# A change to a kernel

A Trainium2 kernel in Tile for eight cores. Each change is traced through the code before it is run; then its result is given, and at the end why.

## The reference

~~~python
import numpy as np
import jax
import jax.numpy as jnp
def _softmax(x, axis=-1):
    return jax.nn.softmax(x, axis=axis)
def _gelu(x):
    return jax.nn.gelu(x, approximate=True)
def _silu(x):
    return jax.nn.silu(x)
def _sigmoid(x):
    return jax.nn.sigmoid(x)
def _layernorm(x, axis=-1, eps=1e-5):
    m = jnp.mean(x, axis=axis, keepdims=True)
    v = jnp.var(x, axis=axis, keepdims=True)
    return (x - m) / jnp.sqrt(v + eps)
def _scatter_add(tgt, idx, src, axis=0):
    return tgt.at[idx].add(src)
def _segment_sum(src, seg, n):
    return jax.ops.segment_sum(src, seg, n)
kernel_name = 'mk_conv_seq_d1_conv_nhwc512_e2e14b'
def setup_float32(seed: int = 0):
    np.random.seed(seed)
    _w = jnp.asarray
    def _rec_inputs():
        import jax
        import jax.numpy as jnp
        _gk = jax.random.key(0)
        x = 7.22e-05 + 1 * jax.random.normal(jax.random.fold_in(_gk, 1), (16, 32, 32, 512), jnp.float32)
        return x
    x = _rec_inputs()
    def _L0_conv_setup():
        import jax, jax.numpy as jnp
        import numpy as np
        GROUPS = 32
        EPS = 0.001
        def group_norm(x, gamma, beta):
            B, H, W, C = x.shape
            g = GROUPS
            xg = x.reshape(B, H, W, g, C // g)
            mean = jnp.mean(xg, axis=(1, 2, 4), keepdims=True)
            var = jnp.var(xg, axis=(1, 2, 4), keepdims=True)
            xn = (xg - mean) * jax.lax.rsqrt(var + EPS)
            xn = xn.reshape(B, H, W, C)
            return xn * gamma + beta
        key = jax.random.key(0)
        ks = jax.random.split(key, 8)
        B, H, W, C = (16, 32, 32, 512)
        s = C ** (-0.5)
        return {'x': jax.random.normal(ks[0], (B, H, W, C), jnp.float32), 'gamma': jnp.ones((C,), jnp.float32), 'beta': jnp.zeros((C,), jnp.float32), 'wq': jax.random.normal(ks[1], (C, C), jnp.float32) * s, 'bq': jnp.zeros((C,), jnp.float32), 'wk': jax.random.normal(ks[2], (C, C), jnp.float32) * s, 'bk': jnp.zeros((C,), jnp.float32), 'wv': jax.random.normal(ks[3], (C, C), jnp.float32) * s, 'bv': jnp.zeros((C,), jnp.float32), 'wp': jax.random.normal(ks[4], (C, C), jnp.float32) * s, 'bp': jnp.zeros((C,), jnp.float32), 'index': 0}
    _L0_conv_all = _L0_conv_setup()
    _L0_conv_in = {k: v for k, v in _L0_conv_all.items() if k in ('gamma', 'beta', 'wq', 'bq', 'wk', 'bk', 'wv', 'bv', 'wp', 'bp', )}
    del _L0_conv_all
    return {
        "x": x,
        "L0_conv_gamma": _L0_conv_in["gamma"],
        "L0_conv_beta": _L0_conv_in["beta"],
        "L0_conv_wq": _L0_conv_in["wq"],
        "L0_conv_bq": _L0_conv_in["bq"],
        "L0_conv_wk": _L0_conv_in["wk"],
        "L0_conv_bk": _L0_conv_in["bk"],
        "L0_conv_wv": _L0_conv_in["wv"],
        "L0_conv_bv": _L0_conv_in["bv"],
        "L0_conv_wp": _L0_conv_in["wp"],
        "L0_conv_bp": _L0_conv_in["bp"],
    }
def reference_float32(x, L0_conv_gamma, L0_conv_beta, L0_conv_wq, L0_conv_bq, L0_conv_wk, L0_conv_bk, L0_conv_wv, L0_conv_bv, L0_conv_wp, L0_conv_bp):
    import jax
    import jax.numpy as jnp
    def _L0_conv_ref(x, gamma, beta, wq, bq, wk, bk, wv, bv, wp, bp, index):
        import jax, jax.numpy as jnp
        import numpy as np
        GROUPS = 32
        EPS = 0.001
        def group_norm(x, gamma, beta):
            B, H, W, C = x.shape
            g = GROUPS
            xg = x.reshape(B, H, W, g, C // g)
            mean = jnp.mean(xg, axis=(1, 2, 4), keepdims=True)
            var = jnp.var(xg, axis=(1, 2, 4), keepdims=True)
            xn = (xg - mean) * jax.lax.rsqrt(var + EPS)
            xn = xn.reshape(B, H, W, C)
            return xn * gamma + beta
        B, H, W, C = x.shape
        N = H * W
        residual = x
        xn = group_norm(x, gamma, beta)
        xf = xn.reshape(B, N, C)
        q = xf @ wq + bq
        k = xf @ wk + bk
        v = xf @ wv + bv
        scores = jnp.einsum('bnc,bmc->bnm', q, k) * C ** (-0.5)
        attn = jax.nn.softmax(scores, axis=-1)
        out = jnp.einsum('bnm,bmc->bnc', attn, v)
        out = out @ wp + bp
        return out.reshape(B, H, W, C) + residual
    def _gn(v, G=32, eps=1e-5):
        B_, H_, W_, C_ = v.shape
        g = v.reshape(B_, H_, W_, G, C_ // G)
        m = jnp.mean(g, axis=(1, 2, 4), keepdims=True)
        s = jnp.var(g, axis=(1, 2, 4), keepdims=True)
        return ((g - m) / jnp.sqrt(s + eps)).reshape(v.shape)
    def _ln_c(v, eps=1e-6):
        m = jnp.mean(v, axis=-1, keepdims=True)
        s = jnp.var(v, axis=-1, keepdims=True)
        return (v - m) / jnp.sqrt(s + eps)
    def _ln_t(v, eps=1e-5):
        m = jnp.mean(v, axis=-1, keepdims=True)
        s = jnp.var(v, axis=-1, keepdims=True)
        return (v - m) / jnp.sqrt(s + eps)
    def _to_tokens(v):
        B_, H_, W_, C_ = v.shape
        return v.reshape(B_, H_ * W_, C_)
    def _from_tokens(t, like):
        return t.reshape(like.shape)
    x = _L0_conv_ref(x, L0_conv_gamma, L0_conv_beta, L0_conv_wq, L0_conv_bq, L0_conv_wk, L0_conv_bk, L0_conv_wv, L0_conv_bv, L0_conv_wp, L0_conv_bp, 0)
    return x
_drawn_inputs = setup_float32
def setup_float32(seed=0):
    import zlib
    import numpy as np
    out = dict(_drawn_inputs(seed))
    spreads = {'L0_conv_gamma': (1.0, 0.2),
     'L0_conv_beta': (0.0, 0.1),
     'L0_conv_bq': (0.0, 0.8),
     'L0_conv_bk': (0.0, 0.8),
     'L0_conv_bv': (0.0, 0.1),
     'L0_conv_bp': (0.0, 0.1)}
    factors = {}
    for name, (base, spread) in spreads.items():
        noise = np.random.default_rng([zlib.crc32(name.encode()), seed]).standard_normal(out[name].shape)
        drawn = base * np.exp(spread * noise) if base else spread * noise
        out[name] = jnp.asarray(drawn.astype(out[name].dtype))
    for name, factor in factors.items():
        out[name] = (out[name] * factor).astype(out[name].dtype)
    return out
def setup_inputs():
    return {k: jnp.asarray(v).astype(jnp.bfloat16) for k, v in setup_float32(0).items()}
def reference(**inputs):
    out = reference_float32(**{k: v.astype(jnp.float32) for k, v in inputs.items()})
    return jax.tree.map(lambda v: v.astype(jnp.bfloat16), out)
~~~

## The kernel

This version passes the check below.

~~~python
import numpy as np
import concourse.bass as bass
import concourse.tile as tile
from concourse import mybir
from concourse.libnrt import (
    PhysicalAddress,
    get_dma_mask_from_physical,
    logical_to_physical_core_id,
)
BF = mybir.dt.bfloat16
F32 = mybir.dt.float32
ACTF = mybir.ActivationFunctionType
OP = mybir.AluOpType
N_CORES = 8
NB = 2
N = 1024
C = 512
KT = 4
NT = 8
EPS = 0.001
def input_shard_spec():
    return {"x": (("core_a", "core_b", "hbm"), None, None, None)}
def kernel(tc, ins, outs):
    nc = tc.nc
    x = ins["x"].rearrange("b h w c -> b (h w) c")
    out = outs[0].rearrange("b h w c -> b (h w) c")
    PE = nc.tensor
    V = nc.vector
    S = nc.scalar
    G = nc.gpsimd
    with (
        tc.tile_pool(name="const", bufs=1) as cp,
        tc.tile_pool(name="big", bufs=1) as bp,
        tc.tile_pool(name="recv", bufs=1) as rp,
        tc.tile_pool(name="work", bufs=2) as wp_,
        tc.tile_pool(name="small", bufs=4) as sp,
        tc.tile_pool(name="psA", bufs=3, space=bass.MemoryType.PSUM) as psA,
        tc.tile_pool(name="psT", bufs=2, space=bass.MemoryType.PSUM) as psT,
        tc.tile_pool(name="psO", bufs=2, space=bass.MemoryType.PSUM) as psO,
        tc.tile_pool(name="psS", bufs=1, space=bass.MemoryType.PSUM) as psS,
        tc.tile_pool(name="wstage", bufs=1) as ws,
    ):
        ident_d = nc.inline_tensor(np.eye(128, dtype=np.float32), name="ident_c")
        grp = np.kron(np.eye(8), np.full((16, 16), 1.0 / 16)).astype(np.float32)
        grp_d = nc.inline_tensor(grp, name="grp_c")
        ident_f = cp.tile([128, 128], F32, name="ident_f")
        ident = cp.tile([128, 128], BF, name="ident")
        grpm = cp.tile([128, 128], F32, name="grpm")
        nc.scalar.dma_start(ident_f[:], ident_d[:])
        nc.scalar.dma_start(grpm[:], grp_d[:])
        V.tensor_copy(ident[:], ident_f[:])
        ones_f = cp.tile([128, 1], F32, name="ones_f")
        V.memset(ones_f[:], 1.0)
        negh = cp.tile([128, 1], F32, name="negh")
        V.memset(negh[:], -0.5)
        x_sb = [bp.tile([128, NT, C], BF, name=f"x_sb{b}") for b in range(NB)]
        def load_x(b):
            src = x[b].rearrange("(p j) c -> p j c", j=NT)
            for h in range(2):
                nc.sync.dma_start(x_sb[b][:, 4 * h : 4 * h + 4], src[:, 4 * h : 4 * h + 4])
        load_x(0)
        raw = {}
        for w in ("wq", "wk", "wv", "wp"):
            raw[w] = ws.tile([128, KT, C], BF, name=f"raw_{w}")
            nc.scalar.dma_start(
                raw[w][:], ins[f"L0_conv_{w}"].rearrange("(k p) d -> p k d", p=128)
            )
        vecs = {}
        for v in ("gamma", "beta", "bq", "bv"):
            vecs[v] = cp.tile([128, KT], BF, name=f"vec_{v}")
            nc.gpsimd.dma_start(
                vecs[v][:], ins[f"L0_conv_{v}"].rearrange("(k p) -> p k", p=128)
            )
        bp_b = cp.tile([128, C], BF, name="bp_b")
        nc.gpsimd.dma_start(
            bp_b[:], ins["L0_conv_bp"].rearrange("(o c) -> o c", o=1).broadcast_to([128, C])
        )
        load_x(1)
        gam_f = cp.tile([128, KT], F32, name="gam_f")
        bet_f = cp.tile([128, KT], F32, name="bet_f")
        V.tensor_copy(gam_f[:], vecs["gamma"][:])
        V.tensor_copy(bet_f[:], vecs["beta"][:])
        xnT = [bp.tile([128, KT, N], BF, name=f"xnT{b}") for b in range(NB)]
        def norm(b):
            for ct in range(KT):
                pt = psT.tile([128, N], BF, name="pt")
                for j in range(NT):
                    PE.transpose(
                        pt[:, j * 128 : (j + 1) * 128],
                        x_sb[b][:, j, ct * 128 : (ct + 1) * 128],
                        ident[:],
                    )
                st = sp.tile([128, 2, 6], F32, name="st")
                for h in range(2):
                    V.bn_stats(st[:, h], pt[:, h * 512 : (h + 1) * 512])
                mv = sp.tile([128, 2], F32, name="mv")
                V.bn_aggr(mv[:], st[:])
                me = sp.tile([128, 2], F32, name="me")
                V.tensor_copy(me[:, 0:1], mv[:, 0:1])
                V.scalar_tensor_tensor(
                    me[:, 1:2], mv[:, 0:1], mv[:, 0:1], mv[:, 1:2], OP.mult, OP.add
                )
                pg = psS.tile([128, 2], F32, name="pg")
                PE.matmul(pg[:], grpm[:], me[:], start=True, stop=True)
                gm = sp.tile([128, 2], F32, name="gm")
                V.tensor_copy(gm[:], pg[:])
                nv = sp.tile([128, 1], F32, name="nv")
                V.scalar_tensor_tensor(
                    nv[:], gm[:, 0:1], gm[:, 0:1], gm[:, 1:2], OP.mult, OP.subtract
                )
                ve = sp.tile([128, 1], F32, name="ve")
                V.tensor_scalar(ve[:], nv[:], -1.0, EPS, OP.mult, OP.add)
                rs = sp.tile([128, 1], F32, name="rs")
                G.tensor_tensor(rs[:], ve[:], negh[:], OP.pow)
                sc = sp.tile([128, 1], F32, name="sc")
                V.tensor_tensor(sc[:], rs[:], gam_f[:, ct : ct + 1], OP.mult)
                nb = sp.tile([128, 1], F32, name="nb")
                V.tensor_tensor(nb[:], gm[:, 0:1], sc[:], OP.mult)
                V.tensor_tensor(nb[:], bet_f[:, ct : ct + 1], nb[:], OP.subtract)
                V.tensor_scalar(xnT[b][:, ct], pt[:], sc[:], nb[:], OP.mult, OP.add)
        norm(0)
        wT = {}
        for w in ("wk", "wq", "wv"):
            wT[w] = ws.tile([128, KT, C], BF, name=f"T_{w}")
            for dt_ in range(KT):
                pt = psA.tile([128, C], BF, name="pa")
                for ct in range(KT):
                    PE.transpose(
                        pt[:, ct * 128 : (ct + 1) * 128],
                        raw[w][:, ct, dt_ * 128 : (dt_ + 1) * 128],
                        ident[:],
                    )
                S.copy(wT[w][:, dt_], pt[:])
        A = cp.tile([128, KT, C], BF, name="A")
        M = cp.tile([128, KT, C], BF, name="M")
        for dst, l, r in ((A, wT["wq"], wT["wk"]), (M, wT["wv"], raw["wp"])):
            for ct in range(KT):
                pa = psA.tile([128, C], F32, name="pa")
                for k in range(KT):
                    PE.matmul(
                        pa[:], l[:, k, ct * 128 : (ct + 1) * 128], r[:, k],
                        start=(k == 0), stop=(k == KT - 1),
                    )
                S.copy(dst[:, ct], pa[:])
        u = cp.tile([128, KT], F32, name="u")
        pu = psS.tile([128, KT], F32, name="pg")
        for ct in range(KT):
            for k in range(KT):
                PE.matmul(
                    pu[:, ct : ct + 1], wT["wk"][:, k, ct * 128 : (ct + 1) * 128],
                    vecs["bq"][:, k : k + 1], start=(k == 0), stop=(k == KT - 1),
                )
        V.tensor_copy(u[:], pu[:])
        bvb = ws.tile([128, KT, 128], BF, name="bvb")
        for k in range(KT):
            V.tensor_copy(bvb[:, k], vecs["bv"][:, k : k + 1].broadcast_to([128, 128]))
        pc = psA.tile([128, C], F32, name="pa")
        for k in range(KT):
            PE.matmul(pc[:], bvb[:, k], raw["wp"][:, k], start=(k == 0), stop=(k == KT - 1))
        crow = cp.tile([128, C], F32, name="crow")
        V.tensor_tensor(crow[:], pc[:], bp_b[:], OP.add)
        norm(1)
        groups = [list(range(N_CORES))]
        CH = 2
        NCH = NT // CH
        recv = [rp.tile([128, N_CORES - 1, CH, C], BF, name=f"recv{i}") for i in range(NCH)]
        scale = float(C) ** -0.5
        def project(b):
            tT = wp_.tile([128, KT, N], BF, name="tT", bufs=1)
            for ct in range(KT):
                for h in range(2):
                    pa = psA.tile([128, 512], F32, name="pa")
                    for k in range(KT):
                        PE.matmul(
                            pa[:], A[:, k, ct * 128 : (ct + 1) * 128],
                            xnT[b][:, k, h * 512 : (h + 1) * 512],
                            start=(k == 0), stop=(k == KT - 1),
                        )
                    S.activation(
                        tT[:, ct, h * 512 : (h + 1) * 512], pa[:], ACTF.Identity,
                        bias=u[:, ct : ct + 1],
                    )
            vv = wp_.tile([128, NT, C], BF, name="vv", bufs=1)
            for m in range(NT):
                pa = psA.tile([128, 512], F32, name="pa")
                for k in range(KT):
                    PE.matmul(
                        pa[:], xnT[b][:, k, m * 128 : (m + 1) * 128], M[:, k],
                        start=(k == 0), stop=(k == KT - 1),
                    )
                V.tensor_tensor(vv[:, m], pa[:], crow[:], OP.add)
            return tT, vv
        def scores(b, blk, tT):
            PT = wp_.tile([128, NT, 512], BF, name="PT")
            acc = wp_.tile([128, 512], F32, name="acc")
            for m in range(NT):
                pa = psA.tile([128, 512], F32, name="pa")
                for k in range(KT):
                    PE.matmul(
                        pa[:], xnT[b][:, k, m * 128 : (m + 1) * 128],
                        tT[:, k, blk * 512 : (blk + 1) * 512],
                        start=(k == 0), stop=(k == KT - 1),
                    )
                S.activation(PT[:, m], pa[:], ACTF.Exp, scale=scale)
                if m == 1:
                    V.tensor_tensor(acc[:], PT[:, 0], PT[:, 1], OP.add)
                elif m > 1:
                    V.tensor_tensor(acc[:], acc[:], PT[:, m], OP.add)
            pl = psS.tile([128, 4], F32, name="pg")
            for i in range(4):
                PE.matmul(
                    pl[:, i : i + 1], acc[:, i * 128 : (i + 1) * 128], ones_f[:],
                    start=True, stop=True,
                )
            rl = sp.tile([128, 4], F32, name="rl")
            V.reciprocal(rl[:], pl[:])
            return PT, rl
        def pv(b, blk, PT, rl, vv, send):
            for i in range(4):
                j = blk * 4 + i
                if j % CH == 0:
                    stage = wp_.tile([128, CH, C], BF, name="stage")
                po = psO.tile([128, C], F32, name="po")
                for m in range(NT):
                    PE.matmul(
                        po[:], PT[:, m, i * 128 : (i + 1) * 128], vv[:, m],
                        start=(m == 0), stop=(m == NT - 1),
                    )
                V.scalar_tensor_tensor(
                    stage[:, j % CH], po[:], rl[:, i : i + 1], x_sb[b][:, j],
                    OP.mult, OP.add,
                )
                if j % CH == CH - 1:
                    send(j // CH, stage)
        out_v = out.rearrange("(r b) (p j) c -> b p r j c", b=NB, j=NT)
        for b in range(NB):
            tT, vv = project(b)
            with tc.collective(
                replica_groups=groups, shared_outs=[r[:] for r in recv], sems=NCH, alternate_barrier_sems=True,
            ) as cc:
                def send(ch, stage):
                    js = slice(ch * CH, (ch + 1) * CH)
                    for arm in tc.SwitchCoreId(
                        [mybir.EngineType.Pool, mybir.EngineType.SP], n=512
                    ):
                        rank = arm.logical % N_CORES
                        base = arm.logical - rank
                        root = PhysicalAddress.from_phys(
                            logical_to_physical_core_id(base, arm.node_id_4, trn_type="TRN2")
                        )
                        if rank == 0:
                            inc = 0
                            for r in range(1, N_CORES):
                                src = logical_to_physical_core_id(
                                    base + r, arm.node_id_4, trn_type="TRN2"
                                )
                                inc += get_dma_mask_from_physical(src, root.phys).bit_count()
                            nc.sync.dma_start(out_v[b, :, 0, js], stage[:])
                            cc.wait_entry_barrier(synchronizes=[])
                            cc.wait_inc(cc.sems[ch], inc, acquire=[recv[ch][:]])
                            nc.sync.dma_start(out_v[b, :, 1:, js], recv[ch][:])
                        else:
                            mask = get_dma_mask_from_physical(arm.pa.phys, root.phys)
                            cc.remote_dma(
                                recv[ch][:, rank - 1], stage[:], remote_sem=cc.sems[ch],
                                pid=root.pnc, routing_id=root.rid, dma_engine_mask=mask,
                            )
                for blk in range(2):
                    PT, rl = scores(b, blk, tT)
                    pv(b, blk, PT, rl, vv, send)
~~~

## The check

Each version is built for the chip and then run in the instruction-level simulator with its race detector on. The run must end, and the outputs must be finite and agree with the reference within bounds. A version can fail by a data race, a semaphore race, a deadlock, NaN or inf, wrong values, a read of memory that it has not written, or a refusal by the build. The simulator fills memory that was never written with NaN and refuses most reads of bytes that still belong to an earlier tile. Tile gives a tile its slot at its first write; tiles of one tag take their slots in the order in which the code first writes them, while other ready work may be reordered; a deadlock over slots is found when the kernel is built.

## Change 1, to the kernel above

~~~diff
--- before.py
+++ after.py
@@ -1,3 +1,4 @@
+import ml_dtypes
 import numpy as np
 import concourse.bass as bass
 import concourse.tile as tile
@@ -11,6 +12,7 @@
 F32 = mybir.dt.float32
 ACTF = mybir.ActivationFunctionType
 OP = mybir.AluOpType
+ENG = mybir.EngineType
 N_CORES = 8
 NB = 2
 N = 1024
@@ -18,187 +20,242 @@
 KT = 4
 NT = 8
 EPS = 0.001
+QB = 256
+NQ = N // QB
+HC = C // 2
+PAY = HC + 4
 def input_shard_spec():
-    return {"x": (("core_a", "core_b", "hbm"), None, None, None)}
+    row4 = (("core_a", "core_b"), None)
+    return {
+        "x": (("core_a", "core_b", "hbm"), None, None, None),
+        "L0_conv_wq": row4,
+        "L0_conv_wv": row4,
+        "L0_conv_wk": ("hbm", None),
+        "L0_conv_wp": (None, "hbm"),
+        "L0_conv_bp": ("hbm",),
+    }
 def kernel(tc, ins, outs):
     nc = tc.nc
     x = ins["x"].rearrange("b h w c -> b (h w) c")
     out = outs[0].rearrange("b h w c -> b (h w) c")
+    out_v = out.rearrange("(r b) (p j) c -> b p r j c", b=NB, j=NT)
     PE = nc.tensor
     V = nc.vector
     S = nc.scalar
     G = nc.gpsimd
+    groups = [list(range(N_CORES))]
+    scale = float(C) ** -0.5
     with (
         tc.tile_pool(name="const", bufs=1) as cp,
         tc.tile_pool(name="big", bufs=1) as bp,
         tc.tile_pool(name="recv", bufs=1) as rp,
-        tc.tile_pool(name="work", bufs=2) as wp_,
-        tc.tile_pool(name="small", bufs=4) as sp,
+        tc.tile_pool(name="work", bufs=2) as wk_,
+        tc.tile_pool(name="small", bufs=2) as sp,
         tc.tile_pool(name="psA", bufs=3, space=bass.MemoryType.PSUM) as psA,
         tc.tile_pool(name="psT", bufs=2, space=bass.MemoryType.PSUM) as psT,
         tc.tile_pool(name="psO", bufs=2, space=bass.MemoryType.PSUM) as psO,
         tc.tile_pool(name="psS", bufs=1, space=bass.MemoryType.PSUM) as psS,
-        tc.tile_pool(name="wstage", bufs=1) as ws,
+        tc.manual_schedule(engines={ENG.PE}),
     ):
-        ident_d = nc.inline_tensor(np.eye(128, dtype=np.float32), name="ident_c")
-        grp = np.kron(np.eye(8), np.full((16, 16), 1.0 / 16)).astype(np.float32)
-        grp_d = nc.inline_tensor(grp, name="grp_c")
+        ident = cp.tile([128, 128], BF, name="ident")
         ident_f = cp.tile([128, 128], F32, name="ident_f")
-        ident = cp.tile([128, 128], BF, name="ident")
         grpm = cp.tile([128, 128], F32, name="grpm")
-        nc.scalar.dma_start(ident_f[:], ident_d[:])
-        nc.scalar.dma_start(grpm[:], grp_d[:])
-        V.tensor_copy(ident[:], ident_f[:])
+        ident_d = nc.inline_tensor(np.eye(128).astype(ml_dtypes.bfloat16), name="ident_c")
+        identf_d = nc.inline_tensor(np.eye(128, dtype=np.float32), name="identf_c")
+        grp_d = nc.inline_tensor(
+            np.kron(np.eye(8), np.full((16, 16), 1.0 / 16)).astype(np.float32), name="grp_c"
+        )
+        wq_sh = cp.tile([128, C], BF, name="wq_sh")
+        wk_sh = cp.tile([128, 2, C], BF, name="wk_sh")
+        wv_sh = cp.tile([128, C], BF, name="wv_sh")
+        wp_sh = cp.tile([128, KT, HC], BF, name="wp_sh")
+        x_sb = [bp.tile([128, NT, C], BF, name=f"x_sb{b}") for b in range(NB)]
+        x_src = [x[b].rearrange("(p j) c -> p j c", j=NT) for b in range(NB)]
+        nc.scalar.dma_start(ident[:], ident_d[:])
+        nc.sync.dma_start(wk_sh[:], ins["L0_conv_wk"].rearrange("(i p) d -> p i d", p=128))
+        nc.sync.dma_start(wq_sh[:], ins["L0_conv_wq"][:, :])
+        for q in range(4):
+            nc.sync.dma_start(x_sb[0][:, 2 * q : 2 * q + 2], x_src[0][:, 2 * q : 2 * q + 2])
+        nc.sync.dma_start(wv_sh[:], ins["L0_conv_wv"][:, :])
+        nc.sync.dma_start(wp_sh[:], ins["L0_conv_wp"].rearrange("(k p) d -> p k d", p=128))
+        for q in range(2):
+            nc.sync.dma_start(x_sb[1][:, 4 * q : 4 * q + 4], x_src[1][:, 4 * q : 4 * q + 4])
+        vecs = {}
+        for v, n in (("bq", KT), ("gamma", KT), ("beta", KT), ("bv", KT), ("bp", 2)):
+            vecs[v] = cp.tile([128, n], BF, name=f"vec_{v}")
+        nc.gpsimd.dma_start(vecs["bq"][:], ins["L0_conv_bq"].rearrange("(k p) -> p k", p=128))
+        nc.gpsimd.dma_start(grpm[:], grp_d[:])
+        for v in ("gamma", "beta", "bv", "bp"):
+            nc.gpsimd.dma_start(vecs[v][:], ins[f"L0_conv_{v}"].rearrange("(k p) -> p k", p=128))
+        nc.scalar.dma_start(ident_f[:], identf_d[:])
         ones_f = cp.tile([128, 1], F32, name="ones_f")
         V.memset(ones_f[:], 1.0)
-        negh = cp.tile([128, 1], F32, name="negh")
+        ones_b = cp.tile([128, 1], BF, name="ones_b")
+        V.memset(ones_b[:], 1.0)
+        negh = cp.tile([128, KT], F32, name="negh")
         V.memset(negh[:], -0.5)
-        x_sb = [bp.tile([128, NT, C], BF, name=f"x_sb{b}") for b in range(NB)]
-        def load_x(b):
-            src = x[b].rearrange("(p j) c -> p j c", j=NT)
-            for h in range(2):
-                nc.sync.dma_start(x_sb[b][:, 4 * h : 4 * h + 4], src[:, 4 * h : 4 * h + 4])
-        load_x(0)
-        raw = {}
-        for w in ("wq", "wk", "wv", "wp"):
-            raw[w] = ws.tile([128, KT, C], BF, name=f"raw_{w}")
-            nc.scalar.dma_start(
-                raw[w][:], ins[f"L0_conv_{w}"].rearrange("(k p) d -> p k d", p=128)
-            )
-        vecs = {}
-        for v in ("gamma", "beta", "bq", "bv"):
-            vecs[v] = cp.tile([128, KT], BF, name=f"vec_{v}")
-            nc.gpsimd.dma_start(
-                vecs[v][:], ins[f"L0_conv_{v}"].rearrange("(k p) -> p k", p=128)
-            )
-        bp_b = cp.tile([128, C], BF, name="bp_b")
-        nc.gpsimd.dma_start(
-            bp_b[:], ins["L0_conv_bp"].rearrange("(o c) -> o c", o=1).broadcast_to([128, C])
-        )
-        load_x(1)
+        payA = cp.tile([128, PAY], BF, name="payA")
+        payM = cp.tile([128, PAY], BF, name="payM")
+        GA = cp.tile([128, N_CORES, PAY], BF, name="GA")
+        GM = cp.tile([128, N_CORES, PAY], BF, name="GM")
+        wqT = cp.tile([128, KT, 128], BF, name="wqT")
+        wkT = cp.tile([128, KT, HC], BF, name="wkT")
+        wvT = cp.tile([128, KT, 128], BF, name="wvT")
+        def tr128(dst, src):
+            pt = psA.tile([128, KT, 128], BF, name="pa")
+            for k in range(KT):
+                PE.transpose(pt[:, k], src[:, k * 128 : (k + 1) * 128], ident[:])
+            S.copy(dst, pt[:])
+        def product(pay, lT, r):
+            pa = psA.tile([128, HC], F32, name="pa")
+            for k in range(KT):
+                PE.matmul(pa[:], lT[:, k], r[:, k], start=(k == 0), stop=(k == KT - 1))
+            V.tensor_copy(pay[:, :HC], pa[:])
+        def vec_product(w, v):
+            pu = psS.tile([128, 2], F32, name="pg")
+            for i in range(2):
+                for k in range(KT):
+                    PE.matmul(
+                        pu[:, i : i + 1], w[:, k, i * 128 : (i + 1) * 128],
+                        v[:, k : k + 1], start=(k == 0), stop=(k == KT - 1),
+                    )
+            return pu
+        for i in range(2):
+            tr128(wkT[:, :, i * 128 : (i + 1) * 128], wk_sh[:, i])
+        tr128(wqT[:], wq_sh[:])
+        product(payA, wqT, wkT)
+        pu = vec_product(wkT, vecs["bq"])
+        V.tensor_copy(payA[:, HC:].bitcast(F32), pu[:])
+        xT = [bp.tile([128, KT, N], BF, name=f"xT{b}") for b in range(NB)]
+        xnT = [bp.tile([128, KT, N], BF, name=f"xnT{b}") for b in range(NB)]
+        def transpose_x(b, q):
+            pt = psT.tile([128, KT, 2, 128], BF, name="pt")
+            for jj in range(2):
+                for ct in range(KT):
+                    PE.transpose(
+                        pt[:, ct, jj], x_sb[b][:, 2 * q + jj, ct * 128 : (ct + 1) * 128], ident[:]
+                    )
+            S.copy(
+                xT[b][:, :, q * 256 : (q + 1) * 256],
+                pt[:].rearrange("p k j n -> p k (j n)"),
+            )
+        gram = psO.tile([128, KT, 128], F32, name="po")
+        sums = psO.tile([128, KT], F32, name="po")
+        for q in range(4):
+            transpose_x(0, q)
+            for j in (2 * q, 2 * q + 1):
+                for ct in range(KT):
+                    blk = x_sb[0][:, j, ct * 128 : (ct + 1) * 128]
+                    PE.matmul(gram[:, ct], blk, blk, start=(j == 0 and ct == 0),
+                              stop=(j == NT - 1), skip_group_check=True)
+                    PE.matmul(sums[:, ct : ct + 1], blk, ones_b[:],
+                              start=(j == 0 and ct == 0), stop=(j == NT - 1),
+                              skip_group_check=True)
+        me0 = sp.tile([128, 2, KT], F32, name="me")
+        junk = sp.tile([128, 128], F32, name="junk", bufs=1)
+        for ct in range(KT):
+            V.scalar_tensor_tensor(
+                junk[:], gram[:, ct], 1.0 / N, ident_f[:], OP.mult, OP.mult,
+                accum_out=me0[:, 1, ct : ct + 1],
+            )
+        V.tensor_scalar(me0[:, 0], sums[:], 1.0 / N, None, OP.mult)
         gam_f = cp.tile([128, KT], F32, name="gam_f")
         bet_f = cp.tile([128, KT], F32, name="bet_f")
+        def finish_norm(b, me):
+            pg = psS.tile([128, 2, KT], F32, name="pg")
+            PE.matmul(pg[:], grpm[:], me[:], start=True, stop=True)
+            gm = sp.tile([128, 2, KT], F32, name="gm")
+            V.tensor_copy(gm[:], pg[:])
+            m2 = sp.tile([128, KT], F32, name="m2")
+            V.tensor_tensor(m2[:], gm[:, 0], gm[:, 0], OP.mult)
+            ve = sp.tile([128, KT], F32, name="ve")
+            V.scalar_tensor_tensor(ve[:], gm[:, 1], EPS, m2[:], OP.add, OP.subtract)
+            rs = sp.tile([128, KT], F32, name="rs")
+            G.tensor_tensor(rs[:], ve[:], negh[:], OP.pow)
+            sc = sp.tile([128, KT], F32, name="sc")
+            V.tensor_tensor(sc[:], rs[:], gam_f[:], OP.mult)
+            nb = sp.tile([128, KT], F32, name="nb")
+            V.tensor_tensor(nb[:], gm[:, 0], sc[:], OP.mult)
+            V.tensor_tensor(nb[:], bet_f[:], nb[:], OP.subtract)
+            for ct in range(KT):
+                V.tensor_scalar(
+                    xnT[b][:, ct], xT[b][:, ct], sc[:, ct : ct + 1], nb[:, ct : ct + 1],
+                    OP.mult, OP.add,
+                )
         V.tensor_copy(gam_f[:], vecs["gamma"][:])
         V.tensor_copy(bet_f[:], vecs["beta"][:])
-        xnT = [bp.tile([128, KT, N], BF, name=f"xnT{b}") for b in range(NB)]
-        def norm(b):
+        finish_norm(0, me0)
+        tr128(wvT[:], wv_sh[:])
+        product(payM, wvT, wp_sh)
+        pc = vec_product(wp_sh, vecs["bv"])
+        bp_f = cp.tile([128, 2], F32, name="bp_f")
+        V.tensor_copy(bp_f[:], vecs["bp"][:])
+        V.tensor_tensor(payM[:, HC:].bitcast(F32), pc[:], bp_f[:], OP.add)
+        with tc.collective(
+            replica_groups=groups, shared_outs=[GA[:], GM[:]], sems=2,
+            alternate_barrier_sems=True,
+        ) as cc:
+            incA = cc.remote_dma_broadcast_einops(
+                GA[:], payA[:], remote_sem=cc.sems[0], repeat="R p f -> S p R f"
+            )
+            incM = cc.remote_dma_broadcast_einops(
+                GM[:], payM[:], remote_sem=cc.sems[1], repeat="R p f -> S p R f"
+            )
+            cc.wait_inc(cc.sems[0], incA, acquire=[GA[:]])
+            cc.wait_inc(cc.sems[1], incM, acquire=[GM[:]])
+        for q in range(4):
+            transpose_x(1, q)
+        crow = cp.tile([128, C], F32, name="crow")
+        def make_crow():
+            cb = cp.tile([128, KT, 128], F32, name="cb")
+            pcr = psA.tile([128, C], F32, name="pa")
             for ct in range(KT):
-                pt = psT.tile([128, N], BF, name="pt")
-                for j in range(NT):
-                    PE.transpose(
-                        pt[:, j * 128 : (j + 1) * 128],
-                        x_sb[b][:, j, ct * 128 : (ct + 1) * 128],
-                        ident[:],
-                    )
-                st = sp.tile([128, 2, 6], F32, name="st")
-                for h in range(2):
-                    V.bn_stats(st[:, h], pt[:, h * 512 : (h + 1) * 512])
-                mv = sp.tile([128, 2], F32, name="mv")
-                V.bn_aggr(mv[:], st[:])
-                me = sp.tile([128, 2], F32, name="me")
-                V.tensor_copy(me[:, 0:1], mv[:, 0:1])
-                V.scalar_tensor_tensor(
-                    me[:, 1:2], mv[:, 0:1], mv[:, 0:1], mv[:, 1:2], OP.mult, OP.add
-                )
-                pg = psS.tile([128, 2], F32, name="pg")
-                PE.matmul(pg[:], grpm[:], me[:], start=True, stop=True)
-                gm = sp.tile([128, 2], F32, name="gm")
-                V.tensor_copy(gm[:], pg[:])
-                nv = sp.tile([128, 1], F32, name="nv")
-                V.scalar_tensor_tensor(
-                    nv[:], gm[:, 0:1], gm[:, 0:1], gm[:, 1:2], OP.mult, OP.subtract
-                )
-                ve = sp.tile([128, 1], F32, name="ve")
-                V.tensor_scalar(ve[:], nv[:], -1.0, EPS, OP.mult, OP.add)
-                rs = sp.tile([128, 1], F32, name="rs")
-                G.tensor_tensor(rs[:], ve[:], negh[:], OP.pow)
-                sc = sp.tile([128, 1], F32, name="sc")
-                V.tensor_tensor(sc[:], rs[:], gam_f[:, ct : ct + 1], OP.mult)
-                nb = sp.tile([128, 1], F32, name="nb")
-                V.tensor_tensor(nb[:], gm[:, 0:1], sc[:], OP.mult)
-                V.tensor_tensor(nb[:], bet_f[:, ct : ct + 1], nb[:], OP.subtract)
-                V.tensor_scalar(xnT[b][:, ct], pt[:], sc[:], nb[:], OP.mult, OP.add)
-        norm(0)
-        wT = {}
-        for w in ("wk", "wq", "wv"):
-            wT[w] = ws.tile([128, KT, C], BF, name=f"T_{w}")
-            for dt_ in range(KT):
-                pt = psA.tile([128, C], BF, name="pa")
+                src = GM[:, ct // 2, HC + 2 * (ct % 2) : HC + 2 * (ct % 2) + 2].bitcast(F32)
+                V.tensor_copy(cb[:, ct], src.broadcast_to([128, 128]))
+            for ct in range(KT):
+                PE.matmul(pcr[:, ct * 128 : (ct + 1) * 128], cb[:, ct], ident_f[:],
+                          start=True, stop=True)
+            V.tensor_copy(crow[:], pcr[:])
+        def project_t(b):
+            tT = wk_.tile([128, KT, N], BF, name="tT")
+            for h in range(2):
                 for ct in range(KT):
-                    PE.transpose(
-                        pt[:, ct * 128 : (ct + 1) * 128],
-                        raw[w][:, ct, dt_ * 128 : (dt_ + 1) * 128],
-                        ident[:],
-                    )
-                S.copy(wT[w][:, dt_], pt[:])
-        A = cp.tile([128, KT, C], BF, name="A")
-        M = cp.tile([128, KT, C], BF, name="M")
-        for dst, l, r in ((A, wT["wq"], wT["wk"]), (M, wT["wv"], raw["wp"])):
-            for ct in range(KT):
-                pa = psA.tile([128, C], F32, name="pa")
-                for k in range(KT):
-                    PE.matmul(
-                        pa[:], l[:, k, ct * 128 : (ct + 1) * 128], r[:, k],
-                        start=(k == 0), stop=(k == KT - 1),
-                    )
-                S.copy(dst[:, ct], pa[:])
-        u = cp.tile([128, KT], F32, name="u")
-        pu = psS.tile([128, KT], F32, name="pg")
-        for ct in range(KT):
-            for k in range(KT):
-                PE.matmul(
-                    pu[:, ct : ct + 1], wT["wk"][:, k, ct * 128 : (ct + 1) * 128],
-                    vecs["bq"][:, k : k + 1], start=(k == 0), stop=(k == KT - 1),
-                )
-        V.tensor_copy(u[:], pu[:])
-        bvb = ws.tile([128, KT, 128], BF, name="bvb")
-        for k in range(KT):
-            V.tensor_copy(bvb[:, k], vecs["bv"][:, k : k + 1].broadcast_to([128, 128]))
-        pc = psA.tile([128, C], F32, name="pa")
-        for k in range(KT):
-            PE.matmul(pc[:], bvb[:, k], raw["wp"][:, k], start=(k == 0), stop=(k == KT - 1))
-        crow = cp.tile([128, C], F32, name="crow")
-        V.tensor_tensor(crow[:], pc[:], bp_b[:], OP.add)
-        norm(1)
-        groups = [list(range(N_CORES))]
-        CH = 2
-        NCH = NT // CH
-        recv = [rp.tile([128, N_CORES - 1, CH, C], BF, name=f"recv{i}") for i in range(NCH)]
-        scale = float(C) ** -0.5
-        def project(b):
-            tT = wp_.tile([128, KT, N], BF, name="tT", bufs=1)
-            for ct in range(KT):
-                for h in range(2):
                     pa = psA.tile([128, 512], F32, name="pa")
                     for k in range(KT):
                         PE.matmul(
-                            pa[:], A[:, k, ct * 128 : (ct + 1) * 128],
+                            pa[:], GA[:, 2 * k + ct // 2, (ct % 2) * 128 : (ct % 2) * 128 + 128],
                             xnT[b][:, k, h * 512 : (h + 1) * 512],
                             start=(k == 0), stop=(k == KT - 1),
                         )
+                    u = GA[:, ct // 2, HC + 2 * (ct % 2) : HC + 2 * (ct % 2) + 2].bitcast(F32)
                     S.activation(
-                        tT[:, ct, h * 512 : (h + 1) * 512], pa[:], ACTF.Identity,
-                        bias=u[:, ct : ct + 1],
-                    )
-            vv = wp_.tile([128, NT, C], BF, name="vv", bufs=1)
+                        tT[:, ct, h * 512 : (h + 1) * 512], pa[:], ACTF.Identity, bias=u
+                    )
+            return tT
+        def project_v(b):
+            vv = wk_.tile([128, NT, C], BF, name="vv")
             for m in range(NT):
                 pa = psA.tile([128, 512], F32, name="pa")
                 for k in range(KT):
                     PE.matmul(
-                        pa[:], xnT[b][:, k, m * 128 : (m + 1) * 128], M[:, k],
+                        pa[:].rearrange("p (h c) -> p h c", h=2),
+                        xnT[b][:, k, m * 128 : (m + 1) * 128],
+                        GM[:, 2 * k : 2 * k + 2, :HC],
                         start=(k == 0), stop=(k == KT - 1),
                     )
                 V.tensor_tensor(vv[:, m], pa[:], crow[:], OP.add)
-            return tT, vv
-        def scores(b, blk, tT):
-            PT = wp_.tile([128, NT, 512], BF, name="PT")
-            acc = wp_.tile([128, 512], F32, name="acc")
+            return vv
+        l_all = cp.tile([128, NB * NT], F32, name="l_all")
+        rl = cp.tile([128, NB * NT], F32, name="rl")
+        def scores(b, q, tT):
+            PT = wk_.tile([128, NT, QB], BF, name="PT", bufs=3)
+            acc = wk_.tile([128, QB], F32, name="acc")
             for m in range(NT):
-                pa = psA.tile([128, 512], F32, name="pa")
+                pa = psA.tile([128, QB], F32, name="pa")
                 for k in range(KT):
                     PE.matmul(
                         pa[:], xnT[b][:, k, m * 128 : (m + 1) * 128],
-                        tT[:, k, blk * 512 : (blk + 1) * 512],
+                        tT[:, k, q * QB : (q + 1) * QB],
                         start=(k == 0), stop=(k == KT - 1),
                     )
                 S.activation(PT[:, m], pa[:], ACTF.Exp, scale=scale)
@@ -206,65 +263,121 @@
                     V.tensor_tensor(acc[:], PT[:, 0], PT[:, 1], OP.add)
                 elif m > 1:
                     V.tensor_tensor(acc[:], acc[:], PT[:, m], OP.add)
-            pl = psS.tile([128, 4], F32, name="pg")
-            for i in range(4):
+            return PT, acc
+        stages = {}
+        def pv(b, q, i, PT, acc, vv, send, ch):
+            j = q * 2 + i
+            js, n = ch
+            if i == 0:
+                pl = psS.tile([128, 2], F32, name="pg")
+                for ii in range(2):
+                    PE.matmul(
+                        pl[:, ii : ii + 1], acc[:, ii * 128 : (ii + 1) * 128], ones_f[:],
+                        start=True, stop=True,
+                    )
+                V.tensor_copy(l_all[:, b * NT + j : b * NT + j + 2], pl[:])
+                V.reciprocal(
+                    rl[:, b * NT + j : b * NT + j + 2], l_all[:, b * NT + j : b * NT + j + 2]
+                )
+            if j == js:
+                stages["t"] = wk_.tile([128, 2, C], BF, name="stage", bufs=3)
+            stage = stages["t"]
+            po = psO.tile([128, C], F32, name="po")
+            for m in range(NT):
                 PE.matmul(
-                    pl[:, i : i + 1], acc[:, i * 128 : (i + 1) * 128], ones_f[:],
-                    start=True, stop=True,
+                    po[:], PT[:, m, i * 128 : (i + 1) * 128], vv[:, m],
+                    start=(m == 0), stop=(m == NT - 1),
                 )
-            rl = sp.tile([128, 4], F32, name="rl")
-            V.reciprocal(rl[:], pl[:])
-            return PT, rl
-        def pv(b, blk, PT, rl, vv, send):
-            for i in range(4):
-                j = blk * 4 + i
-                if j % CH == 0:
-                    stage = wp_.tile([128, CH, C], BF, name="stage")
-                po = psO.tile([128, C], F32, name="po")
-                for m in range(NT):
-                    PE.matmul(
-                        po[:], PT[:, m, i * 128 : (i + 1) * 128], vv[:, m],
-                        start=(m == 0), stop=(m == NT - 1),
-                    )
-                V.scalar_tensor_tensor(
-                    stage[:, j % CH], po[:], rl[:, i : i + 1], x_sb[b][:, j],
-                    OP.mult, OP.add,
-                )
-                if j % CH == CH - 1:
-                    send(j // CH, stage)
-        out_v = out.rearrange("(r b) (p j) c -> b p r j c", b=NB, j=NT)
+            V.scalar_tensor_tensor(
+                stage[:, j - js], po[:], rl[:, b * NT + j : b * NT + j + 1], x_sb[b][:, j],
+                OP.mult, OP.add,
+            )
+            if j == js + n - 1:
+                send(js, n, stage)
+        recv = [rp.tile([128, N_CORES - 1, 2, C], BF, name=f"recv{i}") for i in range(NT // 2)]
+        def sender(cc, b, slot_of):
+            def send(js, n, stage):
+                ch = slot_of[js]
+                dst = recv[js // 2]
+                lo = js % 2
+                for arm in tc.SwitchCoreId([ENG.Pool, ENG.SP], n=512):
+                    rank = arm.logical % N_CORES
+                    base = arm.logical - rank
+                    root = PhysicalAddress.from_phys(
+                        logical_to_physical_core_id(base, arm.node_id_4, trn_type="TRN2")
+                    )
+                    if rank == 0:
+                        inc = 0
+                        for r in range(1, N_CORES):
+                            src = logical_to_physical_core_id(
+                                base + r, arm.node_id_4, trn_type="TRN2"
+                            )
+                            inc += get_dma_mask_from_physical(src, root.phys).bit_count()
+                        nc.sync.dma_start(out_v[b, :, 0, js : js + n], stage[:, :n])
+                        cc.wait_entry_barrier(synchronizes=[])
+                        cc.wait_inc(cc.sems[ch], inc, acquire=[dst[:, :, lo : lo + n]])
+                        nc.sync.dma_start(out_v[b, :, 1:, js : js + n], dst[:, :, lo : lo + n])
+                    else:
+                        mask = get_dma_mask_from_physical(arm.pa.phys, root.phys)
+                        cc.remote_dma(
+                            dst[:, rank - 1, lo : lo + n], stage[:, :n], remote_sem=cc.sems[ch],
+                            pid=root.pnc, routing_id=root.rid, dma_engine_mask=mask,
+                        )
+            return send
+        def chunks(b):
+            sizes = [2, 2, 2, 2] if b == 0 else [2, 2, 2, 1, 1]
+            starts = np.cumsum([0] + sizes[:-1]).tolist()
+            return {j: (s, n) for s, n in zip(starts, sizes) for j in range(s, s + n)}, {
+                s: i for i, s in enumerate(starts)
+            }
+        tT = {0: project_t(0)}
+        blocks = {}
+        def sc(b, q):
+            blocks[b, q] = scores(b, q, tT[b])
+        sc(0, 0)
+        make_crow()
+        vv = {0: project_v(0)}
+        me1 = sp.tile([128, 2, KT], F32, name="me")
+        for ct in range(KT):
+            st = sp.tile([128, 2, 6], F32, name="st")
+            for h in range(2):
+                V.bn_stats(st[:, h], xT[1][:, ct, h * 512 : (h + 1) * 512])
+            mv = sp.tile([128, 2], F32, name="mv")
+            V.bn_aggr(mv[:], st[:])
+            V.tensor_copy(me1[:, 0, ct : ct + 1], mv[:, 0:1])
+            V.scalar_tensor_tensor(
+                me1[:, 1, ct : ct + 1], mv[:, 0:1], mv[:, 0:1], mv[:, 1:2], OP.mult, OP.add
+            )
         for b in range(NB):
-            tT, vv = project(b)
+            ch_of, slot_of = chunks(b)
             with tc.collective(
-                replica_groups=groups, shared_outs=[r[:] for r in recv], sems=NCH, alternate_barrier_sems=True,
+                replica_groups=groups, shared_outs=[r[:] for r in recv], sems=len(slot_of),
+                alternate_barrier_sems=True,
             ) as cc:
-                def send(ch, stage):
-                    js = slice(ch * CH, (ch + 1) * CH)
-                    for arm in tc.SwitchCoreId(
-                        [mybir.EngineType.Pool, mybir.EngineType.SP], n=512
-                    ):
-                        rank = arm.logical % N_CORES
-                        base = arm.logical - rank
-                        root = PhysicalAddress.from_phys(
-                            logical_to_physical_core_id(base, arm.node_id_4, trn_type="TRN2")
-                        )
-                        if rank == 0:
-                            inc = 0
-                            for r in range(1, N_CORES):
-                                src = logical_to_physical_core_id(
-                                    base + r, arm.node_id_4, trn_type="TRN2"
-                                )
-                                inc += get_dma_mask_from_physical(src, root.phys).bit_count()
-                            nc.sync.dma_start(out_v[b, :, 0, js], stage[:])
-                            cc.wait_entry_barrier(synchronizes=[])
-                            cc.wait_inc(cc.sems[ch], inc, acquire=[recv[ch][:]])
-                            nc.sync.dma_start(out_v[b, :, 1:, js], recv[ch][:])
-                        else:
-                            mask = get_dma_mask_from_physical(arm.pa.phys, root.phys)
-                            cc.remote_dma(
-                                recv[ch][:, rank - 1], stage[:], remote_sem=cc.sems[ch],
-                                pid=root.pnc, routing_id=root.rid, dma_engine_mask=mask,
-                            )
-                for blk in range(2):
-                    PT, rl = scores(b, blk, tT)
-                    pv(b, blk, PT, rl, vv, send)
+                send = sender(cc, b, slot_of)
+                def out_tile(q, i):
+                    PT, acc = blocks[b, q]
+                    pv(b, q, i, PT, acc, vv[b], send, ch_of[2 * q + i])
+                sc(b, 1)
+                out_tile(0, 0)
+                out_tile(0, 1)
+                sc(b, 2)
+                if b == 0:
+                    finish_norm(1, me1)
+                out_tile(1, 0)
+                out_tile(1, 1)
+                if b == 0:
+                    sc(b, 3)
+                    out_tile(2, 0)
+                    out_tile(2, 1)
+                    tT[1] = project_t(1)
+                    out_tile(3, 0)
+                    out_tile(3, 1)
+                    sc(1, 0)
+                    vv[1] = project_v(1)
+                else:
+                    out_tile(2, 0)
+                    sc(b, 3)
+                    out_tile(2, 1)
+                    out_tile(3, 0)
+                    out_tile(3, 1)
~~~

### Trace

1. Hunks in order.
 - Imports add `ml_dtypes` and `ENG`; constants QB=256, NQ=4, HC=256, PAY=260.
 - The shard spec now splits wq and wv rows in 4, wk rows in 2, wp columns in 2, and bp in 2.
 - Pools: `ws` goes, `sp` has 2 buffers, and PE is under `manual_schedule`.
 - Loads fill `wq_sh`, `wk_sh`, `wv_sh`, `wp_sh`, the vectors and the two identities.
 - Each core forms one block of A and of M in `payA` and `payM`; a new collective fills `GA` and `GM`.
 - The batch 0 norm takes its sums from PE (`gram`, `sums`, tag `po`); batch 1 keeps bn_stats, now on `xT`.
 - `make_crow`, `project_t` and `project_v` read the gathered tiles.
 - Scores run in four blocks of 256; tags `PT` (3), `acc` (2), `stage` (3), `tT` and `vv` (2).
 - The sends use chunks of 2, and of 2,2,2,1,1 for batch 1, with 4 and 5 semaphores.

2. Are the weight blocks the right ones? `wq_sh` is [128, 512], `wk_sh` holds 256 rows as [128, 2, 512]. `tr128` puts d on partitions: `wqT[d, k, row]`, `wkT[d, k, row]`. `product(payA, wqT, wkT)` gives sum over d of wq[c,d]·wk[c',d], a [128, 256] block. For x, `out_v` fixes rank as core_a, core_b, hbm with hbm fastest, so rank 2k+h holds row block k and column half h. The read `GA[:, 2 * k + ct // 2, (ct % 2) * 128 : ...]` for k=3, ct=2 takes rank 7, columns 0..127, which is A[384.., 256..]. The index matches. For M, `GM[:, 2 * k : 2 * k + 2, :HC]` is [128, 2, 256], and the output view `p (h c)` has the same shape in one 2 KiB bank.

3. Are the four trailing bf16 columns legal as fp32? `payA[:, HC:].bitcast(F32)` starts at byte 512 and covers 8 bytes, two fp32. In `GA` a rank row is 520 bytes, so the starts are 520r+512 and 520r+516, multiples of 4. For ct=3 the bias is rank 1, second value: hbm=1, i=1, row 384 of u. `vec_product(wkT, bq)` sums wk[row,d]·bq[d], as the old u did. `vec_product(wp_sh, bv)` plus `bp_f` gives the column half of c. Columns 0..255 come from `product` and 256..259 from these writes, so the whole payload is written before it is sent.

4. `vec_product` starts a second group in the bank for i=1. That clears bits but leaves data, as the Trainium skill's PSUM page states, and column 0 has already finished its four matmuls. The `pl` pair and the four `pcr` matmuls each start and stop at once in separate columns, so none loses a partial sum.

5. Does `gram` lose partial sums? The tile is 4·128·4 = 2048 bytes, one bank; `sums` holds the other `po` slot. `start=(j == 0 and ct == 0)` clears once. At j=0, ct=1 the bits of columns 128..255 are clear, so the matmul overwrites; at j=1, ct=0 bits are set and it adds; the last is j=7, ct=3. This is the one-start idiom of the same page, with disjoint columns and PE in program order. The same holds for the four columns of `sums`.

6. The diagonal is taken by `scalar_tensor_tensor(junk, gram[:, ct], 1.0 / N, ident_f, mult, mult, accum_out=...)`: one PSUM input and one SBUF input, fp32 throughout. The question is whether the accumulator adds. The ALU page speaks of an accumulator read, but the builder's choice of operation is not printed. Adding is the natural meaning of a statistic of this form; it stays a small risk.

7. `finish_norm`: `pg` is [128, 2, 4] from `me` of the same shape; `ve = (E[x²] + EPS) - mean²`; pow −0.5 on GpSimd with SBUF operands only. `nb = beta - mean·sc`. `gam_f` and `bet_f` are written just before the first call. Batch 1 writes all of `me1[:, 0]` and `me1[:, 1]` by ct. The local `sc` tile does not clash with the later function `sc`.

8. Token order: `transpose_x` places jj and n as q·256 + jj·128 + n, so column block j holds x_sb's j. A score block q, part i, is j = 2q+i, and `x_sb[b][:, j]` and `rl` column b·8+j agree.

9. `make_crow`: `cb[p, ct, m]` = c[ct·128+p] for every m; matmul with `ident_f` gives c[n] on all output partitions. Operands are both fp32.

10. Slots under fixed PE order. PSUM: 3+2+2+1 = 8 banks, each tile at most 2 KiB. `pg`: pu, norm 0, pc, the first pl, norm 1 and the other pl tiles follow one another, each with a V read that needs no later PE work. `po`: gram and sums are read by V before the first `out_tile`. `PT`: blocks (0,0), (0,1) live, (0,0) used up before (0,2) is written; (0,3) after (0,1); (1,0) after (0,3) is consumed. With three slots no write waits on a later consumer. `acc`, two slots: (0,2) needs (0,0), whose `pl` matmul is issued in `out_tile(0, 0)`, earlier on PE. In batch 1, (1,3) needs (1,1), read in `out_tile(1, 0)`. No cycle appears.

11. Space: constants near 25 KB, big 49152, work 12288+2048+32768+6144 = 53248, recv 57344, small about 1.1 KB; about 186 KB against about 208 KiB.

12. Chunks for batch 1: starts 0,2,4,6,7, slots 0..4. j=6 writes `stage[:, 0]`, sends `stage[:, :1]` to `recv[3]` lo=0; j=7 takes a new stage and lo=1. The root waits on sems 3 and 4 separately, then copies [128, 7, 1, 512]. Only written halves are read, and no two increments share a slot.

13. New collective: broadcasts wait for `payA` and `payM`, which depend on no gathered data. `wait_inc` for `incA`, `incM` acquires the tiles before `project_t(0)` and `make_crow`. Can the barrier semaphores, alternating over three collectives, collide? A core's remote sends in the second follow data from all cores in the first, since `stage` depends on `GM`; every core has therefore passed the first barrier. How the third collective's ready signal is placed is not printed. The GpSimd pow of `finish_norm(1)` lies among the sends; the sends need earlier stages and the collective's entry barrier, so it likely closes no cycle.

14. Weighing: indices, bank flags, slot order, space and semaphores all close on printed lines. The riskiest new access is the fp32 view inside `GA` and `GM`, closed by the 520-byte stride and the `acquire=[GA[:]]` and `acquire=[GM[:]]` waits. Remaining doubt sits in the accumulator operation and the barrier reuse across three collectives. The forecast is that the version passes.

Verdict before the run: it passes the check (chance of passing: 78 in 100).

### Result

The version produced NaN or inf.

~~~text
concourse.bass_interp.WorkerFailure: Worker process crashed during simulation: 2 (exit code 1)
Worker 2 raised bass_rust.NonfiniteError: payM_162 has 2 nan elements, 0.006009615384615385%
~~~

## Trying a fix

The message counts 2 NaN elements in `payM`, a bf16 tile of 128·260 = 33280 elements; 2/33280 is its 0.00601%. Change 1 writes columns 256..259 through `payM[:, HC:].bitcast(F32)`. The 256 fp32 words have 256 low halves, which are arbitrary mantissa bits. Read as bf16, about one in 256 has an all-ones exponent, so one or two NaN or inf patterns are expected. Every payload column is written, and only 2 elements are NaN, so the values themselves are likely finite and the declared type is at fault. Step 3 proved only alignment and coverage. `payA` carries the same slip. The patch makes the payload hold real bf16 numbers: each fp32 value becomes a rounded part and a bf16 remainder, added in fp32 after the gather. This keeps `PAY` and both broadcasts, and nearly all precision.

~~~diff
--- before.py
+++ after.py
@@ -121,4 +121,7 @@
                     )
             return pu
+        def put_split(pay, v):
+            V.tensor_copy(pay[:, HC : HC + 2], v)
+            V.tensor_tensor(pay[:, HC + 2 : HC + 4], v, pay[:, HC : HC + 2], OP.subtract)
         for i in range(2):
             tr128(wkT[:, :, i * 128 : (i + 1) * 128], wk_sh[:, i])
@@ -126,5 +129,5 @@
         product(payA, wqT, wkT)
         pu = vec_product(wkT, vecs["bq"])
-        V.tensor_copy(payA[:, HC:].bitcast(F32), pu[:])
+        put_split(payA, pu[:])
         xT = [bp.tile([128, KT, N], BF, name=f"xT{b}") for b in range(NB)]
         xnT = [bp.tile([128, KT, N], BF, name=f"xnT{b}") for b in range(NB)]
@@ -191,5 +194,7 @@
         bp_f = cp.tile([128, 2], F32, name="bp_f")
         V.tensor_copy(bp_f[:], vecs["bp"][:])
-        V.tensor_tensor(payM[:, HC:].bitcast(F32), pc[:], bp_f[:], OP.add)
+        c_f = cp.tile([128, 2], F32, name="c_f")
+        V.tensor_tensor(c_f[:], pc[:], bp_f[:], OP.add)
+        put_split(payM, c_f[:])
         with tc.collective(
             replica_groups=groups, shared_outs=[GA[:], GM[:]], sems=2,
@@ -208,8 +213,12 @@
         crow = cp.tile([128, C], F32, name="crow")
         def make_crow():
+            c_all = cp.tile([128, 2, 2], F32, name="c_all")
+            V.tensor_tensor(
+                c_all[:], GM[:, 0:2, HC : HC + 2], GM[:, 0:2, HC + 2 : HC + 4], OP.add
+            )
             cb = cp.tile([128, KT, 128], F32, name="cb")
             pcr = psA.tile([128, C], F32, name="pa")
             for ct in range(KT):
-                src = GM[:, ct // 2, HC + 2 * (ct % 2) : HC + 2 * (ct % 2) + 2].bitcast(F32)
+                src = c_all[:, ct // 2, ct % 2 : ct % 2 + 1]
                 V.tensor_copy(cb[:, ct], src.broadcast_to([128, 128]))
             for ct in range(KT):
@@ -228,5 +237,5 @@
                             start=(k == 0), stop=(k == KT - 1),
                         )
-                    u = GA[:, ct // 2, HC + 2 * (ct % 2) : HC + 2 * (ct % 2) + 2].bitcast(F32)
+                    u = u_all[:, ct // 2, ct % 2 : ct % 2 + 1]
                     S.activation(
                         tT[:, ct, h * 512 : (h + 1) * 512], pa[:], ACTF.Identity, bias=u
@@ -331,4 +340,8 @@
                 s: i for i, s in enumerate(starts)
             }
+        u_all = cp.tile([128, 2, 2], F32, name="u_all")
+        V.tensor_tensor(
+            u_all[:], GA[:, 0:2, HC : HC + 2], GA[:, 0:2, HC + 2 : HC + 4], OP.add
+        )
         tT = {0: project_t(0)}
         blocks = {}
~~~

Every payload column now holds a rounded bf16 value, so no raw mantissa half is read as a number. Ranks 0 and 1 supply both halves of `u` and `c`, as before. The subtraction has one PSUM operand, and the new tiles add a few dozen bytes per partition. Both sums read `GA` and `GM` after their acquired waits. The remaining risk is a fault hidden behind this stop, chiefly in the gathers or the later collectives. Chance of passing: 80 in 100.

The patched version passed the check.

The run confirms that raw fp32 words in the bf16 payload were the fault; the patched version was not run on a chip. The patch ends the refusal, because the payload now holds real bf16 values under the same check. It only satisfies the check: the same `u` and `c` reach every core, up to rounding, and no fault that a chip would meet is removed. It gives up some low bits of `u` and `c`, and adds VectorE work. Two corrections: "one or two" patterns should be about one per payload, and "one PSUM operand" fits `payA` only, since `put_split(payM, c_f[:])` reads SBUF alone.

## Why change 1 failed

The rule that decides the case is that the simulator's finiteness check reads each operand in the dtype of the view through which it is read, here bf16 because the broadcast reads `payM[:]` with no bitcast, whatever dtype the bytes were written with. The message's own count agrees with it. The check goes by the access `payM[:]`, not by the tile, though here both are BF. Before the change nothing mixed the two: `u` and `crow` were F32 tiles on each core, and the remote sends carried only the bf16 `stage`.

On a chip the bytes are copied and read back through `.bitcast(F32)`, and the matmuls read only `:HC`, so only the checker objects.

The trace in hindsight. Step 3 went wrong. It asked whether the four trailing columns are "legal as fp32" and tested alignment, stride and who writes them, but never what those bytes are when read as the tile's own BF. The check stated before the run that NaN or inf fails a version, and `payM = cp.tile([128, PAY], BF, ...)` beside `payM[:, HC:].bitcast(F32)` shows arbitrary fp32 low halves in a bf16 tile. These words depend only on the `hbm` half, so the eight cores hold 2 × 256 distinct words in `payA` and 2 × 256 in `payM`. That is about four NaN patterns expected, so one somewhere was very likely.

That the sums are finite is borne out by the patched version: it adds the same `pc[:]` and `bp_f[:]` into the F32 tile `c_f`, and it passed.

Step 14 named the fp32 view as the riskiest access, yet closed it by the 520-byte stride and the acquires, which concern placement and order only. Step 12's "no two increments share a slot" is loose: seven peers raise each slot's semaphore, and the count covers them all. The doubts left in steps 6 and 13, the accumulator form and the barriers over three collectives, are not what the message reports. The patched version leaves both as they were and passed.

To carry over. When a change packs fp32 words into a bf16 tile by `bitcast`, check what the low halves mean in the dtype of each view through which they are read, because this simulator's NaN scan reads them so; about 1 in 256 arbitrary halves read as bf16 is a NaN.
